# A change to a kernel

A Trainium2 kernel in raw Bass. Each change is traced through the code before it is run; then its result is given, and at the end why.

## The inputs

From the reference program:

~~~python
kernel_name = 'mk_conv_seq_d2_conv_nchw512_56f4fe'
~~~

The reference program's inputs, by name, type and shape:

~~~text
x: float32 [4, 512, 64, 64]
L0_conv_wq: float32 [512, 512]
L0_conv_wk: float32 [512, 512]
L0_conv_wv: float32 [512, 512]
L0_conv_dw_kernel: float32 [1536, 1, 5, 5]
L0_conv_pw_kernel: float32 [1536, 8, 1, 1]
L0_conv_proj_kernel: float32 [512, 1024, 1, 1]
L0_conv_bn_gamma: float32 [512]
L0_conv_bn_beta: float32 [512]
L0_conv_bn_mean: float32 [512]
L0_conv_bn_var: float32 [512]
L1_conv_w_branch: float32 [4, 128, 512]
L1_conv_b_branch: float32 [4, 128]
L1_conv_bn_gamma: float32 [4, 128]
L1_conv_bn_beta: float32 [4, 128]
L1_conv_w_att1: float32 [64, 512]
L1_conv_b_att1: float32 [64]
L1_conv_w_att2: float32 [512, 64]
L1_conv_b_att2: float32 [512]
L1_conv_w_fuse: float32 [512, 512]
L1_conv_b_fuse: float32 [512]
L1_conv_ln_gamma: float32 [512]
L1_conv_ln_beta: float32 [512]
~~~

## The kernel

This version passes the check below. Parts that the changes do not touch are left out, as marked.

~~~python
from contextlib import ExitStack
import concourse.bass as bass
from concourse import mybir
F32 = mybir.dt.float32
ALU = mybir.AluOpType
ACT = mybir.ActivationFunctionType
AX_X = mybir.AxisListType.X
P = 128
B, C, H, W = 4, 512, 64, 64
N = H * W
KT = C // P
HD = 8
HEADS = C // HD
HS = 4
SH = HEADS // HS
CH = 512
NCH = N // CH
CR = CH // W
KS = 5
HALO = KS // 2
TS = 4
# ... lines 22 to 24 left out
TO = H // TS
TT = TO * TO
# ... lines 27 to 29 left out
M = HD * PL
# ... lines 31 to 33 left out
SKIP = TN * PL % P
TURNS = BLOCKS // 4
NG = 3 * HEADS
PARTS = [(0, TG // 2), (TG // 2, 3 * TG // 4), (3 * TG // 4, TG)]
IT = B * HS
TILES = 2 * HS
EPS_ATT, EPS_BN, EPS_LN, EPS_GRAD = 1e-15, 1e-5, 1e-6, 1e-8
# ... lines 41 to 47 stand in the diff
    with ExitStack() as ctx:
        def sb(name, shape):
            return ctx.enter_context(nc.sbuf_tensor(name, shape, F32))
        def sem(name):
            return ctx.enter_context(nc.semaphore(name))
# ... lines 53 to 57 left out
        zeros = sb("zeros", [P, KT * W2])
# ... lines 59 to 62 left out
        stored = sem("prep_stored")
# ... lines 64 to 66 left out
        with nc.Block() as block:
            @block.sync
            def _(sp):
                sp.dma_start(dw_sb[:, :], io["dwT"]).then_inc(loaded, 16)
                sp.dma_start(pw_sb[:, :], io["pwT"]).then_inc(loaded, 16)
                sp.dma_start(sel_sb[:, :, :, :].rearrange("k r o p -> k (r o p)"), io["tap_sel"]).then_inc(loaded, 16)
                sp.dma_start(rep_sb[:, :], io["row_rep"]).then_inc(loaded, 16)
                sp.wait_ge(zeroed, 1)
                for b in range(B):
                    for row in (0, H2 - 1):
                        sp.dma_start(dram["x2"][b].rearrange("m p n -> p m n")[:, :, row * W2:(row + 1) * W2],
                                     zeros[:, 0:KT * W2].rearrange("p (m w) -> p m w", w=W2)).then_inc(stored, 16)
                sp.wait_ge(copied, NP + 3)
                for hs in range(HS):
                    sp.dma_start(dram["taps"][hs],
                                 taps_sb[:, hs * 3 * SH:(hs + 1) * 3 * SH, :].rearrange("p g t -> p (g t)")).then_inc(stored, 16)
                sp.wait_ge(stored, 16 * (2 * B + HS))
            @block.tensor
            def _(pe):
                pe.wait_ge(loaded, 64)
                for n in range(NP):
                    if n >= 8:
                        pe.wait_ge(copied, n - 7)
                    for i in range(2):
                        a, b, oy, ox = points[2 * n + i]
                        cols = [(dx, dx - TS * b + ox) for dx in range(KS) if 0 <= dx - TS * b + ox < TS]
                        for dx, rx in cols:
                            last = nc.tensor.matmul(banks[n % 8][:, i * NG:(i + 1) * NG], sel_sb[:, rx, TS * a + oy, :],
                                                    dw_sb[:, :].rearrange("k (g d) -> k g d", d=KS)[:, :, dx],
                                                    start=(dx == cols[0][0]), stop=(dx == cols[-1][0]))
                    last.then_inc(product, 1)
                for n in range(3):
                    pe.wait_ge(copied, NP + n - 7)
                    nc.tensor.matmul(banks[(NP + n) % 8][:, 0:PC], rep_sb[:, :],
                                     pw_sb[:, n * PC:(n + 1) * PC], start=True, stop=True).then_inc(product, 1)
            @block.vector
            def _(dve):
                nc.vector.memset(zeros[:, :], 0.0).then_inc(zeroed, 1)
                for n in range(NP):
                    dve.wait_ge(product, n + 1)
                    nc.vector.tensor_copy(taps_sb[:, :, 2 * n:2 * n + 2],
                                          banks[n % 8][:, 0:2 * NG].rearrange("p (n g) -> p g n", g=NG)).then_inc(copied, 1)
                for n in range(3):
                    dve.wait_ge(product, NP + n + 1)
                    nc.vector.tensor_copy(
                        taps_sb[:, n * NG // 3:(n + 1) * NG // 3, NTAP:GT],
                        banks[(NP + n) % 8][:, 0:PC].rearrange("p (g o) -> p g o", o=HD)).then_inc(copied, 1)
def attention(nc, banks, io, dram):
    with ExitStack() as ctx:
        def sb(name, shape):
            return ctx.enter_context(nc.sbuf_tensor(name, shape, F32))
        def sem(name):
            return ctx.enter_context(nc.semaphore(name))
        XR = 2
        x_sb = sb("x_sb", [P, XR, KT, CH])
        w_sb = sb("w_sb", [P, KT, 3, P])
# ... lines 123 to 140 left out
        const_loaded = sem("att_const_loaded")
# ... lines 142 to 169 left out
        T_Q, T_K, T_V = range(3)
        FIRST_TURN = NCH
        WRITES = len(PARTS)
        KEY_BANK, VALUE_BANK, SCORE_BANK = banks[3], banks[4], banks[5]
# ... lines 174 to 197 left out
        with nc.Block() as block:
# ... lines 199 to 440 left out
            def _(dve):
# ... lines 442 to 505 left out
                pairs(dve, first, steady, final)
            @block.gpsimd
            def _(pool):
                with pool.Fori(0, IT) as it:
                    with pool.Fori(0, SH // 2) as jj:
                        for par in range(2):
                            pool.wait_ge(taps_loaded, 16 * (it + 1))
                            pool.wait_ge(head_done[par], START + SH // 2 * it + jj)
                            for t in range(3):
                                g = taps[:, :, :].rearrange("p (j t) n -> p j t n", t=3)[:, 2 * jj + par, t, :]
                                tap = g[:, 0:NTAP].rearrange("p (d r) -> p d r", r=PL)[:, :, None, :].to_broadcast(
                                    [P, len(SHIFTS), HD, PL])
                                point = g[:, NTAP:GT][:, None, :, None].to_broadcast([P, len(SHIFTS), HD, PL])
# ... lines 519 to 634 stand in the diff
            return ctx.enter_context(nc.sbuf_tensor(name, shape, F32))
        def sem(name):
            return ctx.enter_context(nc.semaphore(name))
        XR = CR + 2
        feat = sb("feat", [P, NE, N])
        xb = sb("xb", [P, KT, XR * W2])
        dx = sb("dx", [P, 2, XR, W])
        side = sb("side", [P, 2, XR, W])
# ... lines 643 to 650 stand in the diff
        w_fuse = sb("w_fuse", [P, KT, C])
        w_image = sb("w_image", [P, KT, C])
        w_att1 = sb("w_att1", [P, KT, HID])
        w_att2 = sb("w_att2", [HID, C])
        b_att1 = sb("b_att1", [HID, 1])
        vec = sb("edge_vec", [P, len(VEC), KT])
        bn_scale = sb("bn_scale", [P, NE])
        bn_shift = sb("bn_shift", [P, NE])
        z_shift = sb("z_shift", [P, KT])
        row_sum = sb("row_sum", [P, KT])
# ... lines 661 to 664 left out
        mean_w = sb("mean_w", [P, P])
        centred = sb("centred", [P, 2, KT, CH])
        square = sb("square", [P, KT, CH])
# ... lines 668 to 675 stand in the diff
        xb_used = [sem(f"xb_used{k}") for k in range(KT)]
        names = ["side", "vert", "dx", "smooth", "diag", "rows", "sobel_v", "sobel_h", "cross",
                 "squares", "sum", "sum_lap", "edges"]
        done = {n: sem(f"{n}_done") for n in names}
        branched = sem("branched")
        feat_ready = sem("feat_ready")
# ... lines 682 to 688 left out
        fused = sem("fused")
        z_evac = [sem(f"z_evac{m}") for m in range(KT)]
        squared = sem("squared")
        var_ready = sem("var_ready")
        std_ready = sem("std_ready")
        rstd_ready = sem("rstd_ready")
        normed = [sem("normed_v"), sem("normed_p")]
        activated = sem("activated")
        out_ready = sem("out_ready")
        x_out_loaded = [sem(f"x_out_loaded{i}") for i in range(2)]
        stored = [sem(f"out_stored{i}") for i in range(2)]
        Z_BANKS, VAR_BANK = banks[4:8], banks[0]
# ... lines 701 to 749 stand in the diff
                            last = nc.tensor.matmul(Z_BANKS[m][:, :], w_image[:, k, m * P:(m + 1) * P],
                                                    feat[:, k, j * CH:(j + 1) * CH], start=(k == 0), stop=(k == KT - 1))
                        last.then_inc(fused, 1)
                def variance(b, j):
                    pe.wait_ge(std_ready, START + NCH * b + j)
                    for m in range(KT):
                        pe.wait_ge(squared, KT * NCH * b + KT * j + m + 1)
# ... lines 757 to 772 stand in the diff
                                                start=(k == 0), stop=(k == KT - 1))
                    last.then_inc(hidden_mm, 1)
                    pe.wait_ge(hidden_ready, b + 1)
                    for m in range(KT):
                        last = nc.tensor.matmul(banks[2][:, m:m + 1], w_att2[:, m * P:(m + 1) * P], hidden[:, 0:1],
                                                start=True, stop=True)
                    last.then_inc(gate_mm, 1)
# ... lines 780 to 807 stand in the diff
                    act.wait_ge(done["sum"], n)
                    nc.scalar.activation(edge[:, s, 0, :].rearrange("p (r w) -> p r w", w=W), sobel_v[:, s, :, :], ACT.Sqrt,
                                         bias=eps[:, 0:1])
                    act.wait_ge(done["sum_lap"], START + n)
                    nc.scalar.activation(edge[:, s, 3, :].rearrange("p (r w) -> p r w", w=W), lap_sq[:, s, :, :], ACT.Sqrt,
                                         bias=eps[:, 1:2]).then_inc(done["edges"], 1)
                def centre(b, j):
                    act.wait_ge(stored[j % 2], 16 * START + 16 * (NCH // 2) * b + 16 * (j // 2))
                    for m in range(KT):
                        act.wait_ge(fused, START + KT * NCH * b + KT * j + m + 1)
                        if m == 0:
                            act.wait_ge(var_ready, START + NCH * b + j)
                        nc.scalar.activation(square[:, m, :], Z_BANKS[m][:, :], ACT.Square,
                                             bias=z_shift[:, m:m + 1]).then_inc(squared, 1)
                        nc.scalar.activation(centred[:, j % 2, m, :], Z_BANKS[m][:, :], ACT.Identity,
                                             bias=z_shift[:, m:m + 1]).then_inc(z_evac[m], 1)
                def finish(b, j):
                    act.wait_ge(var_ready, START + NCH * b + j + 1)
                    act.wait_ge(rstd_ready, START + NCH * b + j)
                    nc.scalar.activation(std[:, :], VAR_BANK[:, :], ACT.Sqrt, bias=eps[:, 2:3]).then_inc(std_ready, 1)
                    for m in range(KT):
# ... lines 829 to 837 stand in the diff
                            if k >= 1:
                                roots(b, j, k - 1)
                        act.wait_ge(branched, START + KT * NCH * b + KT * j + KT)
                        for e in range(NE):
# ... lines 842 to 847 stand in the diff
                    for m in range(KT):
                        nc.scalar.activation(gate[:, m:m + 1], banks[2][:, m:m + 1], ACT.Sigmoid,
                                             bias=v("b_att2")[:, m:m + 1]).then_inc(gate_ready, 1)
                    for j in range(NCH + 1):
                        if j < NCH:
# ... lines 853 to 882 stand in the diff
                    x = xb[:, k, :].rearrange("p (r w) -> p r w", w=W2)
                    dve.wait_ge(xb_loaded[k], 16 * NCH * b + 16 * j + 16)
                    nc.vector.tensor_tensor(dx[:, s, :, :], x[:, :, 2:W2], x[:, :, 0:W], ALU.subtract).then_inc(done["dx"], 1)
                    dve.wait_ge(done["side"], u + 1)
# ... lines 887 to 894 stand in the diff
                    nc.vector.tensor_tensor(sobel_v[:, s, :, :], smooth[:, s, 2:XR, :], smooth[:, s, 0:CR, :],
                                            ALU.subtract).then_inc(done["sobel_v"], 1)
                    dve.wait_ge(done["rows"], u + 1)
# ... lines 898 to 907 stand in the diff
                    nc.vector.reciprocal(rstd[:, :], std[:, :]).then_inc(rstd_ready, 1)
                    dve.wait_ge(rstd_ready, START + NCH * b + j + 1)
                    for m in (0, 2):
                        dve.wait_ge(z_evac[m], START + NCH * b + j + 1)
                        nc.vector.tensor_tensor(centred[:, j % 2, m, :], centred[:, j % 2, m, :], rstd[:, :],
                                                ALU.mult).then_inc(normed[0], 1)
                def residual(b, j):
                    dve.wait_ge(x_out_loaded[j % 2], 16 * (NCH // 2) * b + 16 * (j // 2) + 16)
                    for m in range(KT):
                        dve.wait_ge(activated, KT * NCH * b + KT * j + m + 1)
# ... lines 918 to 927 stand in the diff
                    nc.vector.tensor_scalar(pooled[:, :], row_sum[:, :], 1.0 / N, None, ALU.mult).then_inc(pooled_ready, 1)
                    dve.wait_ge(gate_ready, KT * (b + 1))
                    for k in range(KT):
                        nc.vector.tensor_scalar(w_image[:, k, :], w_fuse[:, k, :], gate[:, k:k + 1], None,
                                                ALU.mult).then_inc(image_ready, 1)
# ... lines 933 to 938 stand in the diff
                    s = k % 2
                    x = xb[:, k, :].rearrange("p (r w) -> p r w", w=W2)
# ... lines 941 to 948 stand in the diff
                    pool.wait_ge(done["squares"], START + n)
# ... lines 950 to 970 stand in the diff
        "tiles": nc.dram_tensor("tiles_dram", [3, P, PL, TN], F32, kind="Internal").ap(),
        "conv_q": nc.dram_tensor("conv_q_dram", [SH, M, TT], F32, kind="Internal").ap(),
        "att": nc.dram_tensor("att_dram", [B, TILES, P, N], F32, kind="Internal").ap(),
        "x2": nc.dram_tensor("x2_dram", [B, KT, P, H2 * W2], F32, kind="Internal").ap(),
    }
    with ExitStack() as ctx:
# ... lines 977 to 983 stand in the diff
           L1_conv_bn_gamma, L1_conv_bn_beta, L1_conv_w_att1, L1_conv_b_att1, L1_conv_w_att2, L1_conv_b_att2,
           L1_conv_w_fuse, L1_conv_b_fuse, L1_conv_ln_gamma, L1_conv_ln_beta):
# ... lines 986 to 1001 left out
    vectors = [a(L0_conv_bn_gamma), a(L0_conv_bn_beta), a(L0_conv_bn_mean), a(L0_conv_bn_var),
               a(L1_conv_b_branch).reshape(C), a(L1_conv_bn_gamma).reshape(C), a(L1_conv_bn_beta).reshape(C),
# ... lines 1004 to 1022 left out
    feeds, io = {}, {}
    for name, value in arrays.items():
        feeds[f"in_{name}"] = np.ascontiguousarray(value)
        io[name] = nc.dram_tensor(f"in_{name}", value.shape, F32, kind="ExternalInput").ap()
# ... lines 1027 to 1030 left out
~~~

## The check

Each version is built for the chip and then run in the instruction-level simulator with its race detector on. The run must end, and the outputs must be finite and agree with the reference within bounds. A version can fail by a data race, a semaphore race, a deadlock, NaN or inf, wrong values, a read of memory that it has not written, or a refusal by the build. The simulator fills memory that was never written with NaN and refuses most reads of bytes that still belong to an earlier tile. The race detector takes semaphore waits and drains, with what follows from them, as order. Queue order serves between TensorE's matmuls and transposes, except in the row-tile case below; on another engine it does not order a compute instruction's write after an earlier compute instruction's read, whatever the distance. It also counts as data races, when nothing orders them, two engines on one PSUM bank and 32-partition quadrant, reads included; two matmuls from different row tiles of one tiling mode into one bank and quadrant; and two Pool instructions in which different Q7 cores both read or both write the same 16 partitions, the cores being counted from each operand's start partition. A wait on an engine's compute instruction covers its earlier compute instructions. Most reads of SBUF or PSUM bytes last written under another tensor's name are refused, padding included.

## Change 1, to the kernel above

~~~diff
--- before.py
+++ after.py
@@ -41,7 +41,7 @@
 NE = 4
 H2, W2 = H + 2, W + 2
 HID = C // 8
-START = 1
+START = 2
 VEC = ["bn0_gamma", "bn0_beta", "bn0_mean", "bn0_var", "b_branch", "bn1_gamma", "bn1_beta",
        "b_att2", "b_fuse", "ln_gamma", "ln_beta"]
 def prepare(nc, banks, io, dram):
@@ -519,116 +519,6 @@
                                 last = nc.gpsimd.tensor_tensor(
                                     toeplitz[:, par, t, :].rearrange("p (d o r) -> p d o r", o=HD, r=PL), tap, point, ALU.mult)
                             last.then_inc(toeplitz_ready, 1)
-def project(nc, banks, io, dram):
-    with ExitStack() as ctx:
-        def sb(name, shape):
-            return ctx.enter_context(nc.sbuf_tensor(name, shape, F32))
-        def sem(name):
-            return ctx.enter_context(nc.semaphore(name))
-        w_sb = sb("proj_w", [P, TILES, C])
-        att = sb("proj_att", [P, 2, TILES, CH])
-        x_sb = sb("proj_x", [P, 2, KT, CH])
-        x2_sb = sb("proj_x2", [P, 2, KT, CR * W2])
-        vec = sb("proj_vec", [P, len(VEC), KT])
-        scale = sb("proj_scale", [P, KT])
-        root = sb("proj_root", [P, KT])
-        shift = sb("proj_shift", [P, KT])
-        eps = sb("proj_eps", [P, 1])
-        const_loaded = sem("proj_const_loaded")
-        set_up = sem("proj_set_up")
-        rooted = sem("proj_rooted")
-        scaled = sem("proj_scaled")
-        att_loaded = [sem(f"att_loaded{i}") for i in range(2)]
-        res_loaded = [sem(f"res_loaded{i}") for i in range(2)]
-        projected = sem("projected")
-        shifted = sem("shifted")
-        summed = [[sem(f"summed{par}{m}") for m in range(KT)] for par in range(2)]
-        x2_written = [sem(f"x2_written{i}") for i in range(2)]
-        CHUNKS = B * NCH
-        def v(name):
-            return vec[:, VEC.index(name), :]
-        with nc.Block() as block:
-            @block.sync
-            def _(sp):
-                for s in x2_written:
-                    sp.sem_inc(s, 16 * START)
-                sp.dma_start(w_sb[:, :, :].rearrange("p t o -> p (t o)"), io["projT"]).then_inc(const_loaded, 16)
-                sp.dma_start(vec[:, :, :].rearrange("p v m -> p (v m)"), io["vec"]).then_inc(const_loaded, 16)
-                def load(i, par):
-                    c = 2 * i + par
-                    n = (c % NCH) * CH
-                    sp.dma_start(att[:, par, :, :], dram["att"][c // NCH].rearrange("t p n -> p t n")[:, :, bass.ds(n, CH)]
-                                 ).then_inc(att_loaded[par], 16)
-                    sp.dma_start(x_sb[:, par, :, :], io["x"][c // NCH].rearrange("(k p) n -> p k n", p=P)[:, :, bass.ds(n, CH)]
-                                 ).then_inc(res_loaded[par], 16)
-                def store(i, par):
-                    c = 2 * i + par
-                    n = (c % NCH) * (CR * W2) + W2
-                    for m in range(KT):
-                        sp.wait_ge(summed[par][m], START + i + 1)
-                    sp.dma_start(dram["x2"][c // NCH].rearrange("m p n -> p m n")[:, :, bass.ds(n, CR * W2)],
-                                 x2_sb[:, par, :, :]).then_inc(x2_written[par], 16)
-                for par in range(2):
-                    load(0, par)
-                with sp.Fori(0, CHUNKS // 2 - 1) as i:
-                    for par in range(2):
-                        store(i, par)
-                        load(i + 1, par)
-                for par in range(2):
-                    store(CHUNKS // 2 - 1, par)
-                for par in range(2):
-                    sp.wait_ge(x2_written[par], 16 * START + 16 * CHUNKS // 2)
-            @block.tensor
-            def _(pe):
-                pe.wait_ge(const_loaded, 32)
-                with pe.Fori(0, CHUNKS // 2) as i:
-                    for par in range(2):
-                        pe.wait_ge(att_loaded[par], 16 * i + 16)
-                        for m in range(KT):
-                            pe.wait_ge(summed[par][m], START + i)
-                            for k in range(TILES):
-                                last = nc.tensor.matmul(banks[KT * par + m][:, :], w_sb[:, k, m * P:(m + 1) * P],
-                                                        att[:, par, k, :], start=(k == 0), stop=(k == TILES - 1))
-                            last.then_inc(projected, 1)
-            @block.scalar
-            def _(act):
-                act.wait_ge(set_up, 1)
-                nc.scalar.activation(root[:, :], v("bn0_var"), ACT.Sqrt, bias=eps[:, 0:1]).then_inc(rooted, 1)
-                act.wait_ge(scaled, 3)
-                with act.Fori(0, CHUNKS // 2) as i:
-                    for par in range(2):
-                        act.wait_ge(res_loaded[par], 16 * i + 16)
-                        for m in range(KT):
-                            nc.scalar.activation(x_sb[:, par, m, :], x_sb[:, par, m, :], ACT.Identity,
-                                                 bias=shift[:, m:m + 1]).then_inc(shifted, 1)
-            @block.vector
-            def _(dve):
-                for s in summed[0] + summed[1]:
-                    dve.sem_inc(s, START)
-                nc.vector.memset(x2_sb[:, :, :, :].rearrange("p a m n -> p (a m n)"), 0.0)
-                nc.vector.memset(eps[:, :], EPS_BN)
-                dve.wait_ge(const_loaded, 32)
-                nc.vector.tensor_copy(shift[:, :], v("bn0_mean")).then_inc(set_up, 1)
-                dve.wait_ge(rooted, 1)
-                nc.vector.reciprocal(scale[:, :], root[:, :]).then_inc(scaled, 1)
-                dve.wait_ge(scaled, 1)
-                nc.vector.tensor_tensor(scale[:, :], scale[:, :], v("bn0_gamma"), ALU.mult).then_inc(scaled, 1)
-                dve.wait_ge(scaled, 2)
-                nc.vector.tensor_tensor(root[:, :], scale[:, :], shift[:, :], ALU.mult).then_inc(rooted, 1)
-                dve.wait_ge(rooted, 2)
-                nc.vector.tensor_tensor(shift[:, :], v("bn0_beta"), root[:, :], ALU.subtract).then_inc(scaled, 1)
-                with dve.Fori(0, CHUNKS // 2) as i:
-                    for par in range(2):
-                        dve.wait_ge(x2_written[par], 16 * START + 16 * i)
-                        for m in range(KT):
-                            c = KT * 2 * i + KT * par + m
-                            dve.wait_ge(shifted, c + 1)
-                            dve.wait_ge(projected, c + 1)
-                            nc.vector.scalar_tensor_tensor(
-                                out=x2_sb[:, par, m, :].rearrange("p (r w) -> p r w", w=W2)[:, :, 1:W + 1],
-                                in0=banks[KT * par + m][:, :].rearrange("p (r w) -> p r w", w=W), scalar=scale[:, m:m + 1],
-                                in1=x_sb[:, par, m, :].rearrange("p (r w) -> p r w", w=W),
-                                op0=ALU.mult, op1=ALU.add).then_inc(summed[par][m], 1)
 def edges(nc, banks, io, dram, out):
     with ExitStack() as ctx:
         def sb(name, shape):
@@ -643,8 +533,6 @@
         smooth = sb("smooth", [P, 2, XR, W])
         sobel_h = sb("sobel_h", [P, 2, CR, W])
         sobel_v = sb("sobel_v", [P, 2, CR, W])
-        lap = sb("lap", [P, 2, CR, W])
-        diag = sb("diag", [P, 2, CR, W])
         lap_sq = sb("lap_sq", [P, 2, CR, W])
         edge = sb("edge", [P, 2, NE, CH])
         w_branch = sb("w_branch", [P, KT, NE, P])
@@ -668,8 +556,23 @@
         std = sb("std", [P, CH])
         rstd = sb("rstd", [P, CH])
         x_out = sb("x_out", [P, 2, KT, CR * W2])
-        eps = sb("edge_eps", [P, 3])
+        w_proj = sb("w_proj", [P, TILES, C])
+        att, x_res, x2_sb = centred, square, x_out[:, 1, :, :]
+        scale = sb("proj_scale", [P, KT])
+        root = sb("proj_root", [P, KT])
+        shift = sb("proj_shift", [P, KT])
+        eps = sb("edge_eps", [P, 4])
         const_loaded = sem("edge_const_loaded")
+        set_up = sem("proj_set_up")
+        rooted = sem("proj_rooted")
+        scaled = sem("proj_scaled")
+        att_loaded = [sem(f"att_loaded{i}") for i in range(2)]
+        att_used = sem("att_used")
+        res_loaded = sem("res_loaded")
+        projected = sem("projected")
+        shifted = sem("shifted")
+        summed = sem("summed")
+        x2_written = sem("x2_written")
         ready = sem("edge_const_ready")
         mean_ready = sem("mean_ready")
         xb_loaded = [sem(f"xb_loaded{k}") for k in range(KT)]
@@ -701,49 +604,102 @@
         def v(name):
             return vec[:, VEC.index(name), :]
         def before(b, j, k):
-            return KT * NCH * b + KT * j + max(k - 1, 0)
+            return KT * NCH * b + KT * j + k - 1
+        def images(start, edge_maps, fusion):
+            def chunks(b, p, eng):
+                edge_maps(b, p, 0, True)
+                with eng.Fori(1, NCH) as j:
+                    edge_maps(b, p, j, False)
+                if p is not None:
+                    edge_maps(None, p, None, False)
+            def run(eng):
+                start()
+                chunks(None, 0, eng)
+                with eng.Fori(0, B - 1) as b:
+                    chunks(b, b + 1, eng)
+                    fusion(b, b + 1)
+                chunks(B - 1, None, eng)
+                fusion(B - 1, None)
+            return run
         with nc.Block() as block:
             @block.sync
             def _(sp):
-                for s in stored:
-                    sp.sem_inc(s, 16 * START)
-                for dst, src in ((w_branch[:, :, :, :].rearrange("p k e o -> p (k e o)"), io["branchT"]),
-                                 (w_fuse[:, :, :].rearrange("p k o -> p (k o)"), io["fuseT"]),
-                                 (w_att1[:, :, :].rearrange("p k o -> p (k o)"), io["att1T"]),
-                                 (w_att2[:, :], io["att2T"]), (b_att1[:, :], io["b_att1"]),
-                                 (vec[:, :, :].rearrange("p v m -> p (v m)"), io["vec"])):
-                    sp.dma_start(dst, src).then_inc(const_loaded, 16)
+                def start():
+                    for s in stored:
+                        sp.sem_inc(s, 16 * START)
+                    for dst, src in ((vec[:, :, :].rearrange("p v m -> p (v m)"), io["vec"]),
+                                     (w_proj[:, :, :].rearrange("p t o -> p (t o)"), io["projT"]),
+                                     (w_branch[:, :, :, :].rearrange("p k e o -> p (k e o)"), io["branchT"]),
+                                     (w_fuse[:, :, :].rearrange("p k o -> p (k o)"), io["fuseT"]),
+                                     (w_att1[:, :, :].rearrange("p k o -> p (k o)"), io["att1T"]),
+                                     (w_att2[:, :], io["att2T"]), (b_att1[:, :], io["b_att1"])):
+                        sp.dma_start(dst, src).then_inc(const_loaded, 16)
+                    def load_out(b, j):
+                        sp.dma_start(x_out[:, j % 2, :, :],
+                                     dram["x2"][b].rearrange("m p n -> p m n")[:, :, (CR * j + 1) * W2:(CR * j + 1 + CR) * W2]
+                                     ).then_inc(x_out_loaded[j % 2], 16)
+                def maps(b, p, j, first):
+                    if b is not None:
+                        if first:
+                            sp.wait_ge(x2_written, 16 * NCH * (b + 1))
+                        for k in range(KT):
+                            sp.wait_ge(xb_used[k], START + NCH * b + j)
+                            sp.dma_start(xb[:, k, :], dram["x2"][b][k][:, bass.ds(j * (CR * W2), XR * W2)]
+                                         ).then_inc(xb_loaded[k], 16)
+                    if p is None:
+                        return
+                    if j is not None:
+                        c = NCH * p + j
+                        n = bass.ds(j * CH, CH)
+                        if first and b is not None:
+                            for i in range(2):
+                                sp.wait_ge(stored[i], 16 * START + 16 * (NCH // 2) * b)
+                        for i in range(2):
+                            if not first:
+                                sp.wait_ge(*((att_used, c), (projected, KT * c))[i])
+                            sp.dma_start(att[:, i, :, :], dram["att"][p].rearrange("t p n -> p t n")[:, i * KT:(i + 1) * KT, n]
+                                         ).then_inc(att_loaded[i], 16)
+                    if not first:
+                        last = NCH - 1 if j is None else j - 1
+                        sp.wait_ge(summed, KT * NCH * p + KT * (last + 1) + KT)
+                        sp.dma_start(dram["x2"][p].rearrange("m p n -> p m n")[:, :, bass.ds(last * (CR * W2) + W2, CR * W2)],
+                                     x2_sb).then_inc(x2_written, 16)
+                    if j is not None:
+                        sp.dma_start(x_res[:, :, :], io["x"][p].rearrange("(k p) n -> p k n", p=P)[:, :, n]
+                                     ).then_inc(res_loaded, 16)
                 def load_out(b, j):
                     sp.dma_start(x_out[:, j % 2, :, :],
                                  dram["x2"][b].rearrange("m p n -> p m n")[:, :, (CR * j + 1) * W2:(CR * j + 1 + CR) * W2]
                                  ).then_inc(x_out_loaded[j % 2], 16)
-                with sp.Fori(0, B) as b:
-                    with sp.Fori(0, NCH) as j:
-                        for k in range(KT):
-                            sp.wait_ge(xb_used[k], START + NCH * b + j)
-                            sp.dma_start(xb[:, k, :], dram["x2"][b][k][:, bass.ds(j * (CR * W2), XR * W2)]).then_inc(xb_loaded[k], 16)
-                    for j in range(NCH):
-                        if j < 2:
-                            sp.wait_ge(out_ready, START + KT * NCH * b)
-                            load_out(b, j)
+                def fusion(b, p):
+                    sp.wait_ge(out_ready, START + KT * NCH * b)
+                    load_out(b, 0)
+                    if p is not None:
+                        sp.wait_ge(x2_written, 16 * NCH * (p + 1))
+                    load_out(b, 1)
                     for j in range(NCH):
                         sp.wait_ge(out_ready, START + KT * NCH * b + KT * (j + 1))
                         sp.dma_start(out[b].rearrange("(m p) n -> p m n", p=P)[:, :, j * CH:(j + 1) * CH],
                                      centred[:, j % 2, :, :]).then_inc(stored[j % 2], 16)
                         if j + 2 < NCH:
                             load_out(b, j + 2)
+                images(start, maps, fusion)(sp)
                 for i in range(2):
                     sp.wait_ge(stored[i], 16 * START + 16 * B * NCH // 2)
             @block.tensor
             def _(pe):
-                for s in (branched, fused, var_ready):
-                    pe.sem_inc(s, START)
-                pe.wait_ge(ready, 2)
-                for k in range(KT):
-                    last = nc.tensor.matmul(banks[4][:, 0:1], mean_w[:, :], v("b_fuse")[:, k:k + 1],
-                                            start=(k == 0), stop=(k == KT - 1))
-                last.then_inc(mean_ready, 1)
-                def fuse(b, j):
+                def start():
+                    for s in (branched, fused, var_ready):
+                        pe.sem_inc(s, START)
+                    pe.wait_ge(ready, 2)
+                    for k in range(KT):
+                        last = nc.tensor.matmul(banks[4][:, 0:1], mean_w[:, :], v("b_fuse")[:, k:k + 1],
+                                                start=(k == 0), stop=(k == KT - 1))
+                    last.then_inc(mean_ready, 1)
+                    pe.wait_ge(ready, 5)
+                def fuse(b, p, j):
+                    if p is not None and j == 0:
+                        pe.wait_ge(summed, KT * NCH * (p + 1) + KT)
                     for m in range(KT):
                         pe.wait_ge(z_evac[m], START + NCH * b + j)
                         for k in range(KT):
@@ -757,16 +713,44 @@
                         last = nc.tensor.matmul(VAR_BANK[:, :], mean_w[:, :], square[:, m, :],
                                                 start=(m == 0), stop=(m == KT - 1))
                     last.then_inc(var_ready, 1)
-                with pe.Fori(0, B) as b:
-                    with pe.Fori(0, NCH) as j:
-                        pe.wait_ge(std_ready, START + NCH * b)
+                def project(p, j, step):
+                    c = NCH * p + j
+                    i, ms = step // 2, (0, 1) if step % 2 == 0 else (2, 3)
+                    if step % 2 == 0:
+                        pe.wait_ge(att_loaded[i], 16 * c + 16)
+                    for m in ms:
+                        if i == 0:
+                            pe.wait_ge(summed, KT * c + m + 1)
+                        for k in range(KT):
+                            last = nc.tensor.matmul(Z_BANKS[m][:, :], w_proj[:, i * KT + k, m * P:(m + 1) * P],
+                                                    att[:, i, k, :], start=(i == 0 and k == 0), stop=(i == 1 and k == KT - 1))
+                        if i == 1 and m == ms[0]:
+                            last.then_inc(projected, 1)
+                    if i == 0:
+                        if step % 2:
+                            last.then_inc(att_used, 1)
+                    else:
+                        last.then_inc(projected, 1)
+                def maps(b, p, j, first):
+                    if j is None:
+                        return
+                    if b is not None:
+                        if first:
+                            pe.wait_ge(std_ready, START + NCH * b)
+                            if p is not None:
+                                for m in range(KT):
+                                    pe.wait_ge(z_evac[m], START + NCH * b)
                         pe.wait_ge(feat_ready, START + NE * NCH * b + NE * j)
-                        for k in range(KT):
+                    for k in range(KT):
+                        if p is not None:
+                            project(p, j, k)
+                        if b is not None:
                             pe.wait_ge(done["edges"], START + KT * NCH * b + KT * j + k + 1)
                             for e in range(NE):
                                 last = nc.tensor.matmul(banks[e][:, :], w_branch[:, k, e, :], edge[:, k % 2, e, :],
                                                         start=(k == 0), stop=(k == KT - 1))
                             last.then_inc(branched, 1)
+                def fusion(b, p):
                     pe.wait_ge(pooled_ready, b + 1)
                     for k in range(KT):
                         last = nc.tensor.matmul(banks[1][0:HID, 0:1], w_att1[:, k, :], pooled[:, k:k + 1],
@@ -780,28 +764,32 @@
                     pe.wait_ge(image_ready, KT * (b + 1))
                     for j in range(NCH + 1):
                         if j < NCH:
-                            fuse(b, j)
+                            fuse(b, p, j)
                         if j >= 1:
                             variance(b, j - 1)
+                images(start, maps, fusion)(pe)
             @block.scalar
             def _(act):
-                for s in [done["squares"], done["edges"], feat_ready, std_ready] + z_evac:
-                    act.sem_inc(s, START)
-                act.wait_ge(ready, 5)
+                def start():
+                    for s in [done["squares"], done["edges"], feat_ready, std_ready] + z_evac:
+                        act.sem_inc(s, START)
+                    act.wait_ge(set_up, 1)
+                    nc.scalar.activation(root[:, :], v("bn0_var"), ACT.Sqrt, bias=eps[:, 3:4]).then_inc(rooted, 1)
+                    act.wait_ge(scaled, 3)
+                    act.wait_ge(ready, 5)
                 def squares(b, j, k):
                     s = k % 2
                     n = KT * NCH * b + KT * j + k + 1
                     act.wait_ge(branched, START + before(b, j, k))
                     act.wait_ge(done["sum_lap"], START + before(b, j, k))
                     act.wait_ge(done["diag"], n)
-                    nc.scalar.activation(edge[:, s, 2, :].rearrange("p (r w) -> p r w", w=W), diag[:, s, :, :], ACT.Abs)
+                    nc.scalar.activation(edge[:, s, 2, :], edge[:, s, 2, :], ACT.Abs)
                     act.wait_ge(done["sobel_h"], n)
                     nc.scalar.activation(sobel_h[:, s, :, :], sobel_h[:, s, :, :], ACT.Square)
                     nc.scalar.activation(sobel_v[:, s, :, :], sobel_v[:, s, :, :], ACT.Square)
                     act.wait_ge(xb_used[k], START + NCH * b + j + 1)
-                    nc.scalar.activation(lap_sq[:, s, :, :], lap[:, s, :, :], ACT.Square)
-                    nc.scalar.activation(edge[:, s, 1, :].rearrange("p (r w) -> p r w", w=W), lap[:, s, :, :],
-                                         ACT.Abs).then_inc(done["squares"], 1)
+                    nc.scalar.activation(lap_sq[:, s, :, :], edge[:, s, 1, :].rearrange("p (r w) -> p r w", w=W), ACT.Square)
+                    nc.scalar.activation(edge[:, s, 1, :], edge[:, s, 1, :], ACT.Abs).then_inc(done["squares"], 1)
                 def roots(b, j, k):
                     s = k % 2
                     n = KT * NCH * b + KT * j + k + 1
@@ -829,9 +817,10 @@
                         act.wait_ge(normed[m % 2], START + KT // 2 * (NCH * b + j) + m // 2 + 1)
                         nc.scalar.activation(centred[:, j % 2, m, :], centred[:, j % 2, m, :], ACT.Gelu,
                                              scale=v("ln_gamma")[:, m:m + 1], bias=v("ln_beta")[:, m:m + 1]).then_inc(activated, 1)
-                with act.Fori(0, B) as b:
-                    act.wait_ge(fused, START + KT * NCH * b)
-                    with act.Fori(0, NCH) as j:
+                def maps(b, p, j, first):
+                    if b is not None:
+                        if first:
+                            act.wait_ge(fused, START + KT * NCH * b)
                         for k in range(KT + 1):
                             if k < KT:
                                 squares(b, j, k)
@@ -842,6 +831,12 @@
                             nc.scalar.activation(feat[:, e, bass.ds(j * CH, CH)], banks[e][:, :], ACT.Gelu,
                                                  scale=bn_scale[:, e:e + 1], bias=bn_shift[:, e:e + 1],
                                                  accum_out=pool_sum[:, e, bass.ds(j, 1)]).then_inc(feat_ready, 1)
+                    if p is not None and j is not None:
+                        act.wait_ge(res_loaded, 16 * NCH * p + 16 * j + 16)
+                        for m in range(KT):
+                            nc.scalar.activation(x_res[:, m, :], x_res[:, m, :], ACT.Identity,
+                                                 bias=shift[:, m:m + 1]).then_inc(shifted, 1)
+                def fusion(b, p):
                     act.wait_ge(hidden_mm, b + 1)
                     nc.scalar.activation(hidden[:, :], banks[1][0:HID, 0:1], ACT.Gelu, bias=b_att1[:, 0:1]).then_inc(hidden_ready, 1)
                     act.wait_ge(gate_mm, b + 1)
@@ -853,30 +848,44 @@
                             centre(b, j)
                         if j >= 1:
                             finish(b, j - 1)
+                images(start, maps, fusion)(act)
             @block.vector
             def _(dve):
-                for s in [done["cross"], rstd_ready, normed[0], out_ready] + xb_used:
-                    dve.sem_inc(s, START)
-                nc.vector.memset(mean_w[:, :], 1.0 / C).then_inc(ready, 1)
-                nc.vector.memset(eps[:, 0:1], EPS_GRAD)
-                nc.vector.memset(eps[:, 1:2], 2 * EPS_GRAD)
-                nc.vector.memset(eps[:, 2:3], EPS_LN)
-                dve.wait_ge(const_loaded, 96)
-                nc.vector.tensor_scalar(bn_scale[:, :], v("bn1_gamma"), float((1.0 + EPS_BN) ** -0.5), None,
-                                        ALU.mult).then_inc(ready, 1)
-                dve.wait_ge(ready, 2)
-                nc.vector.tensor_tensor(bn_shift[:, :], bn_scale[:, :], v("b_branch"), ALU.mult).then_inc(ready, 1)
-                dve.wait_ge(ready, 3)
-                nc.vector.tensor_tensor(bn_shift[:, :], bn_shift[:, :], v("bn1_beta"), ALU.add).then_inc(ready, 1)
-                dve.wait_ge(mean_ready, 1)
-                nc.vector.tensor_scalar(z_shift[:, :], v("b_fuse"), banks[4][:, 0:1], None, ALU.subtract).then_inc(ready, 1)
-                nc.vector.tensor_reduce(row_sum[:, :], w_fuse[:, :, :], AX_X, ALU.add).then_inc(ready, 1)
-                dve.wait_ge(ready, 6)
-                nc.vector.tensor_scalar(row_sum[:, :], row_sum[:, :], 1.0 / C, None, ALU.mult).then_inc(ready, 1)
-                dve.wait_ge(ready, 7)
-                for k in range(KT):
-                    nc.vector.tensor_scalar(w_fuse[:, k, :], w_fuse[:, k, :], row_sum[:, k:k + 1], None,
-                                            ALU.subtract).then_inc(ready, 1)
+                def start():
+                    for s in [done["cross"], rstd_ready, normed[0], out_ready] + xb_used:
+                        dve.sem_inc(s, START)
+                    nc.vector.memset(mean_w[:, :], 1.0 / C).then_inc(ready, 1)
+                    nc.vector.memset(eps[:, 0:1], EPS_GRAD)
+                    nc.vector.memset(eps[:, 1:2], 2 * EPS_GRAD)
+                    nc.vector.memset(eps[:, 2:3], EPS_LN)
+                    nc.vector.memset(x2_sb, 0.0)
+                    nc.vector.memset(eps[:, 3:4], EPS_BN)
+                    dve.sem_inc(summed, KT)
+                    dve.wait_ge(const_loaded, 112)
+                    nc.vector.tensor_copy(shift[:, :], v("bn0_mean")).then_inc(set_up, 1)
+                    dve.wait_ge(rooted, 1)
+                    nc.vector.reciprocal(scale[:, :], root[:, :]).then_inc(scaled, 1)
+                    dve.wait_ge(scaled, 1)
+                    nc.vector.tensor_tensor(scale[:, :], scale[:, :], v("bn0_gamma"), ALU.mult).then_inc(scaled, 1)
+                    dve.wait_ge(scaled, 2)
+                    nc.vector.tensor_tensor(root[:, :], scale[:, :], shift[:, :], ALU.mult).then_inc(rooted, 1)
+                    dve.wait_ge(rooted, 2)
+                    nc.vector.tensor_tensor(shift[:, :], v("bn0_beta"), root[:, :], ALU.subtract).then_inc(scaled, 1)
+                    nc.vector.tensor_scalar(bn_scale[:, :], v("bn1_gamma"), float((1.0 + EPS_BN) ** -0.5), None,
+                                            ALU.mult).then_inc(ready, 1)
+                    dve.wait_ge(ready, 2)
+                    nc.vector.tensor_tensor(bn_shift[:, :], bn_scale[:, :], v("b_branch"), ALU.mult).then_inc(ready, 1)
+                    dve.wait_ge(ready, 3)
+                    nc.vector.tensor_tensor(bn_shift[:, :], bn_shift[:, :], v("bn1_beta"), ALU.add).then_inc(ready, 1)
+                    dve.wait_ge(mean_ready, 1)
+                    nc.vector.tensor_scalar(z_shift[:, :], v("b_fuse"), banks[4][:, 0:1], None, ALU.subtract).then_inc(ready, 1)
+                    nc.vector.tensor_reduce(row_sum[:, :], w_fuse[:, :, :], AX_X, ALU.add).then_inc(ready, 1)
+                    dve.wait_ge(ready, 6)
+                    nc.vector.tensor_scalar(row_sum[:, :], row_sum[:, :], 1.0 / C, None, ALU.mult).then_inc(ready, 1)
+                    dve.wait_ge(ready, 7)
+                    for k in range(KT):
+                        nc.vector.tensor_scalar(w_fuse[:, k, :], w_fuse[:, k, :], row_sum[:, k:k + 1], None,
+                                                ALU.subtract).then_inc(ready, 1)
                 def stencils(b, j, k):
                     s = k % 2
                     u = KT * NCH * b + KT * j + k
@@ -887,8 +896,9 @@
                     nc.vector.scalar_tensor_tensor(out=smooth[:, s, :, :], in0=x[:, :, 1:W + 1], scalar=2.0, in1=side[:, s, :, :],
                                                    op0=ALU.mult, op1=ALU.add).then_inc(done["smooth"], 1)
                     dve.wait_ge(done["dx"], u + 1)
-                    dve.wait_ge(done["squares"], START + before(b, j, k))
-                    nc.vector.tensor_tensor(diag[:, s, :, :], dx[:, s, 2:XR, :], dx[:, s, 0:CR, :], ALU.subtract).then_inc(done["diag"], 1)
+                    dve.wait_ge(branched, START + before(b, j, k))
+                    maps_of = edge[:, s, :, :].rearrange("p e (r w) -> p e r w", w=W)
+                    nc.vector.tensor_tensor(maps_of[:, 2, :, :], dx[:, s, 2:XR, :], dx[:, s, 0:CR, :], ALU.subtract).then_inc(done["diag"], 1)
                     dve.wait_ge(done["edges"], START + before(b, j, k))
                     nc.vector.tensor_tensor(sobel_h[:, s, :, :], dx[:, s, 2:XR, :], dx[:, s, 0:CR, :], ALU.add).then_inc(done["rows"], 1)
                     dve.wait_ge(done["smooth"], u + 1)
@@ -898,10 +908,10 @@
                     nc.vector.scalar_tensor_tensor(out=sobel_h[:, s, :, :], in0=dx[:, s, 1:XR - 1, :], scalar=2.0,
                                                    in1=sobel_h[:, s, :, :], op0=ALU.mult, op1=ALU.add).then_inc(done["sobel_h"], 1)
                     dve.wait_ge(done["vert"], u + 1)
-                    nc.vector.tensor_tensor(lap[:, s, :, :], lap[:, s, :, :], side[:, s, 1:XR - 1, :], ALU.add).then_inc(done["cross"], 1)
+                    nc.vector.tensor_tensor(maps_of[:, 1, :, :], maps_of[:, 1, :, :], side[:, s, 1:XR - 1, :], ALU.add).then_inc(done["cross"], 1)
                     dve.wait_ge(done["cross"], START + u + 1)
-                    nc.vector.scalar_tensor_tensor(out=lap[:, s, :, :], in0=x[:, 1:XR - 1, 1:W + 1], scalar=-4.0,
-                                                   in1=lap[:, s, :, :], op0=ALU.mult, op1=ALU.add).then_inc(xb_used[k], 1)
+                    nc.vector.scalar_tensor_tensor(out=maps_of[:, 1, :, :], in0=x[:, 1:XR - 1, 1:W + 1], scalar=-4.0,
+                                                   in1=maps_of[:, 1, :, :], op0=ALU.mult, op1=ALU.add).then_inc(xb_used[k], 1)
                 def norm(b, j):
                     dve.wait_ge(std_ready, START + NCH * b + j + 1)
                     dve.wait_ge(normed[1], START + KT // 2 * (NCH * b + j))
@@ -918,10 +928,25 @@
                         y = centred[:, j % 2, m, :].rearrange("p (r w) -> p r w", w=W)
                         nc.vector.tensor_tensor(y, y, x_out[:, j % 2, m, :].rearrange("p (r w) -> p r w", w=W2)[:, :, 1:W + 1],
                                                 ALU.add).then_inc(out_ready, 1)
-                with dve.Fori(0, B) as b:
-                    with dve.Fori(0, NCH) as j:
-                        for k in range(KT):
+                def add_residual(p, last, ms):
+                    c = KT * NCH * p + KT * last
+                    if ms[0] == 0:
+                        dve.wait_ge(x2_written, 16 * NCH * p + 16 * last)
+                    for m in ms:
+                        dve.wait_ge(shifted, c + m + 1)
+                        dve.wait_ge(projected, c + m + 1)
+                        nc.vector.scalar_tensor_tensor(
+                            out=x2_sb[:, m, :].rearrange("p (r w) -> p r w", w=W2)[:, :, 1:W + 1],
+                            in0=Z_BANKS[m][:, :].rearrange("p (r w) -> p r w", w=W), scalar=scale[:, m:m + 1],
+                            in1=x_res[:, m, :].rearrange("p (r w) -> p r w", w=W),
+                            op0=ALU.mult, op1=ALU.add).then_inc(summed, 1)
+                def maps(b, p, j, first):
+                    for k in range(KT):
+                        if b is not None:
                             stencils(b, j, k)
+                        if p is not None and not first and k < 2:
+                            add_residual(p, NCH - 1 if j is None else j - 1, (2 * k, 2 * k + 1))
+                def fusion(b, p):
                     dve.wait_ge(feat_ready, START + NE * NCH * b + NE * NCH)
                     nc.vector.tensor_reduce(row_sum[:, :], pool_sum[:, :, :], AX_X, ALU.add).then_inc(pool_summed, 1)
                     dve.wait_ge(pool_summed, b + 1)
@@ -933,6 +958,7 @@
                     for j in range(NCH):
                         norm(b, j)
                         residual(b, j)
+                images(start, maps, fusion)(dve)
             @block.gpsimd
             def _(pool):
                 def neighbours(b, j, k):
@@ -941,8 +967,8 @@
                     pool.wait_ge(xb_loaded[k], 16 * NCH * b + 16 * j + 16)
                     pool.wait_ge(done["cross"], START + before(b, j, k))
                     nc.gpsimd.tensor_tensor(side[:, s, :, :], x[:, :, 0:W], x[:, :, 2:W2], ALU.add).then_inc(done["side"], 1)
-                    pool.wait_ge(done["squares"], START + before(b, j, k))
-                    nc.gpsimd.tensor_tensor(lap[:, s, :, :], x[:, 0:CR, 1:W + 1], x[:, 2:XR, 1:W + 1], ALU.add).then_inc(done["vert"], 1)
+                    pool.wait_ge(branched, START + before(b, j, k))
+                    nc.gpsimd.tensor_tensor(edge[:, s, 1, :].rearrange("p (r w) -> p r w", w=W), x[:, 0:CR, 1:W + 1], x[:, 2:XR, 1:W + 1], ALU.add).then_inc(done["vert"], 1)
                 def sums(b, j, k):
                     s = k % 2
                     n = KT * NCH * b + KT * j + k + 1
@@ -950,21 +976,25 @@
                     nc.gpsimd.tensor_tensor(sobel_v[:, s, :, :], sobel_v[:, s, :, :], sobel_h[:, s, :, :], ALU.add).then_inc(done["sum"], 1)
                     pool.wait_ge(done["sum"], n)
                     nc.gpsimd.tensor_tensor(lap_sq[:, s, :, :], lap_sq[:, s, :, :], sobel_v[:, s, :, :], ALU.add).then_inc(done["sum_lap"], 1)
-                for s in (done["sum_lap"], normed[1]):
-                    pool.sem_inc(s, START)
-                with pool.Fori(0, B) as b:
-                    with pool.Fori(0, NCH) as j:
-                        for k in range(KT + 1):
-                            if k < KT:
-                                neighbours(b, j, k)
-                            if k >= 1:
-                                sums(b, j, k - 1)
+                def start():
+                    for s in (done["sum_lap"], normed[1]):
+                        pool.sem_inc(s, START)
+                def maps(b, p, j, first):
+                    if b is None:
+                        return
+                    for k in range(KT + 1):
+                        if k < KT:
+                            neighbours(b, j, k)
+                        if k >= 1:
+                            sums(b, j, k - 1)
+                def fusion(b, p):
                     for j in range(NCH):
                         pool.wait_ge(rstd_ready, START + NCH * b + j + 1)
                         for m in (1, 3):
                             pool.wait_ge(z_evac[m], START + NCH * b + j + 1)
                             nc.gpsimd.tensor_tensor(centred[:, j % 2, m, :], centred[:, j % 2, m, :], rstd[:, :],
                                                     ALU.mult).then_inc(normed[1], 1)
+                images(start, maps, fusion)(pool)
 def program(nc, io, out):
     dram = {
         "taps": nc.dram_tensor("taps_dram", [HS, P, 3 * SH * GT], F32, kind="Internal").ap(),
@@ -977,7 +1007,6 @@
         banks = [ctx.enter_context(nc.psum_tensor(f"bank{i}", [P, CH], F32)) for i in range(8)]
         prepare(nc, banks, io, dram)
         attention(nc, banks, io, dram)
-        project(nc, banks, io, dram)
         edges(nc, banks, io, dram, out)
 def kernel(x, L0_conv_wq, L0_conv_wk, L0_conv_wv, L0_conv_dw_kernel, L0_conv_pw_kernel, L0_conv_proj_kernel,
            L0_conv_bn_gamma, L0_conv_bn_beta, L0_conv_bn_mean, L0_conv_bn_var, L1_conv_w_branch, L1_conv_b_branch,
~~~

### Trace

1. The hunks in order.
 - `START` goes from 1 to 2. It touches every `START` wait and `sem_inc`.
 - `project` is removed, with its tensors and semaphores.
 - `lap` and `diag` are removed.
 - `w_proj`, `scale`, `root`, `shift` and a fourth `eps` column are added. `att` aliases `centred`, `x_res` aliases `square`, and `x2_sb` is `x_out[:, 1]`. New semaphores include `att_used`, `summed` and `x2_written`.
 - `before` loses its `max`, and `images` drives each engine.
 - SP: x2 stores, att and x_res loads are woven into the map loop.
 - PE: `project` runs in four steps on banks 4 to 7, and `fuse` waits on `summed`.
 - ACT: `squares` works inside `edge[:, s, 1]` and `edge[:, s, 2]`; the x_res shift is added.
 - DVE: the start-up chain is merged, `stencils` writes into `edge`, and `add_residual` is added.
 - Pool: `vert` goes into `edge[:, s, 1]`.
 - `program` no longer calls `project`.

2. `START` and `before`. With u = KT*NCH*b + KT*j + k, a wait `START + before` needs u-1 completions, so items 0..u-2. Slot s = k % 2 was last used by item u-2, as KT is 4. At u = 0 the value is 1, and `sem_inc(s, START)` gives 2. At u = 4 it needs 3 completions. The last u = 127 needs 126. The count fits two slots. The attention counters sit in lines left out.

3. Space, in bytes per partition.
 - feat 65536, xb 10560, dx + side + smooth 15360, sobel_h + sobel_v + lap_sq 12288, edge 16384: 120128.
 - w_branch, w_fuse, w_image 24576; w_att1, w_att2 3072; mean_w 512: 148288.
 - centred 16384, square 8192, std + rstd 4096, x_out 16896, w_proj 16384: 210240.
 - The printed small tensors (vec 176, and scalars of 4 to 16) and the few in lines 661 to 664 (pool_sum, pooled, hidden, gate) add roughly 500. The Trainium skill (SBUF) gives 224 less 16 KiB, 212992. About 2 KiB remain; the exact total cannot be formed, but no refusal shows.

4. Start-up. Seven DMAs give 112, and DVE waits 112. `set_up` follows the eps memsets, so ACT's wait covers `eps[:, 3:4]`. `scaled` reaches 3 before ACT uses `shift`. The mean matmul into banks[4] is read by the `z_shift` instruction, which makes `ready` 5, and PE does `pe.wait_ge(ready, 5)` before projecting into that bank. Closed.

5. `project` counts. Steps 0 and 1 take i = 0 with m = (0,1) and (2,3); steps 2 and 3 take i = 1. `projected` rises once per m in order, four a chunk. For c = 0, m = 0 PE waits `summed` 1 against the initial 4. For c = 1, m = 0 it waits 5, chunk 0's first sum. For c = 31, m = 3 it waits 128, chunk 30's last. The open groups in banks 4 to 7 share no bank with the branch groups in 0 to 3.

6. Can the interleaving lock? At j = 1 DVE runs stencils k = 0, then residual (0,1), then k = 1, then residual (2,3). Stencil k = 1 needs branched count 4, already made in j = 0. Stencil k = 2 needs count 5, which needs PE project step 0, which needs the sums DVE made after k = 0. SP issues xb and att loads before waiting for `summed`. `shifted` for chunk 0 comes at the end of ACT's j = 0. At `j = None` DVE sums chunk 7 and SP stores it. No cycle.

7. Aliases around fusion. Does the `square` write in `centre` overtake DVE's last read of x_res? ACT waits `fused`, and PE's first `fuse` waits `summed, KT * NCH * (p + 1) + KT`. The same wait frees the Z banks. Are att loads after the output stores? For p = 2, b = 1, SP waits each `stored` for 16*START + 64, the four stores of image 0. For b = 0, the `summed` wait of `j = None` covers chunk 7. Does `load_out(b, 1)` hit an unfinished x2 store? SP waits `x2_written, 16 * NCH * (p + 1)`. The later write of `x2_sb` by DVE follows `residual` through `out_ready`, SP, `att_loaded`, PE and `projected`. Its zero margins survive, because the loaded x2 rows carry zero margins too. Closed.

8. Writers of `edge[:, s, 1]` for item u. Pool waits `branched` for count u-1, so PE has read item u-2. Pool writes and increments `vert`; DVE waits `done["vert"], u + 1`, adds side, increments `cross`, waits it, and writes the Laplacian with `xb_used[k]`. ACT waits `xb_used[k], START + NCH * b + j + 1`. Those cross-engine handoffs are ordered. For `edge[:, s, 2]`, DVE waits `branched`, and ACT waits `done["diag"], n` before one in-place Abs.

9. ACT's own use of slot 1 in `squares`. The lines are
 `nc.scalar.activation(lap_sq[:, s, :, :], edge[:, s, 1, :]..., ACT.Square)` and directly after
 `nc.scalar.activation(edge[:, s, 1, :], edge[:, s, 1, :], ACT.Abs).then_inc(done["squares"], 1)`.
 The first reads the 512 words of `edge[:, s, 1]`; the second, a separate instruction, writes the same words. Does anything order that write after that read? Square has no `then_inc`, and no `act.wait_ge` or drain stands between. The waits on `xb_used`, `sobel_h`, `diag` and `branched` all precede Square, so they cannot imply its completion. ACT's strict FIFO is issue order; the check states that queue order outside TensorE does not order a write after an earlier read. Before the change the read was from `lap` and the write into `edge`, so no overlap existed. The question does not close. It happens at b = 0, j = 0, k = 0, s = 0, and again for every item.

10. Is the finding an artefact of in-place use? Abs reading and writing its own operand is one instruction and raises nothing. The conflict is Square's read against Abs's write. By contrast `lap_sq` reuse is ordered: roots(u-2) increments `edges`, PE waits it and increments `branched`, and ACT waits `branched` before the next write.

11. Anything met earlier? chunks(None, 0) runs only projection, and steps 4 to 6 found its accesses ordered. Later DVE `root` and `shift` overwrites have `scaled` and `rooted` waits. No bank is shared by two engines at once: DVE reads Z_BANKS[m] after `projected`, and PE returns after `summed`.

12. Weighing. Counts, aliases and the pipeline order hold, and space seems to fit with little to spare. The one fault is the unordered read and write of `edge[:, s, 1]` on ACT, present on every schedule from the first image's first map chunk. Values may well come out right in the simulator, but the race detector should report a data race.

Verdict before the run: it fails with a data race (chance of passing: 5 in 100).

### Result

The version passed the check.

## Why change 1 passed

A near version deadlocked:

~~~text
DeadlockException: Deadlock detected!
simulate(): machine quiescent with 44 timeline(s) still parked — deadlock:
  core 0 I-3704: parked on SemWait { wait: SyncWait { sync_type: semaphore, id: 151, ant_name: Some("att_loaded1"), wait_mode: sem_ge_reg, wait_value: None, wait_reg: Some("PE_tmp_3670") }, receive_overhead_ns: 29 }
  core 0 I-4575: parked on SemWait { wait: SyncWait { sync_type: semaphore, id: 154, ant_name: Some("res_loaded"), wait_mode: sem_ge_reg, wait_value: None, wait_reg: Some("Activation_tmp_4572") }, receive_overhead_ns: 8 }
[cut]
~~~

From that version to this one:

~~~diff
--- before.py
+++ after.py
@@ -568,5 +568,5 @@
         scaled = sem("proj_scaled")
         att_loaded = [sem(f"att_loaded{i}") for i in range(2)]
-        att_used = [sem(f"att_used{i}") for i in range(2)]
+        att_used = sem("att_used")
         res_loaded = sem("res_loaded")
         projected = sem("projected")
@@ -657,5 +657,5 @@
                         for i in range(2):
                             if not first:
-                                sp.wait_ge(att_used[i], c)
+                                sp.wait_ge(*((att_used, c), (projected, KT * c))[i])
                             sp.dma_start(att[:, i, :, :], dram["att"][p].rearrange("t p n -> p t n")[:, i * KT:(i + 1) * KT, n]
                                          ).then_inc(att_loaded[i], 16)
@@ -729,5 +729,5 @@
                     if i == 0:
                         if step % 2:
-                            last.then_inc(att_used[0], 1)
+                            last.then_inc(att_used, 1)
                     else:
                         last.then_inc(projected, 1)
~~~

The easiest place to break is the reuse of `att` between chunks. SP must not reload a half before PE has read it, and the semaphore it waits on must really rise.

PE raises `att_used` once a chunk, after step 1 (`if step % 2:` under `i == 0`), when half 0 has been read for all four m. For half 1, `projected` rises four times a chunk in steps 2 and 3. The line `sp.wait_ge(*((att_used, c), (projected, KT * c))[i])` therefore asks at c = 1 for `att_used` 1 and `projected` 4, both reached by chunk 0 alone. At c = 31 it asks for 31 and 124.

The near version waited on `att_used[i]` but incremented only `att_used[0]`. By these lines SP stops before the second load of half 1, since no instruction raises `att_used[1]`; its own entry in the message is cut. PE I-3704 is parked on `att_loaded1`, which that load should raise. Activation I-4575 is parked on `res_loaded`, whose DMA comes later in SP's program. The rule, from the code: every count waited for needs its own increments.

On `edge[:, s, 1, :]`, ACT's Square read and the following in-place Abs write have no wait between them, and the detector accepted them. Neither the message nor the Trainium skill's ScalarE page says why.

On a chip. No chip run of this version is shown, and a pass in the simulator leaves that open.

The trace in hindsight. Step 9 decided the forecast. It took "queue order outside TensorE does not order a write after an earlier read" from the check's text and applied it to `ACT.Square` followed by `ACT.Abs` on `edge[:, s, 1, :]`. The missing wait is real, but the run reported no race. Step 12 called the conflict present on every schedule. Step 10 asked about in-place use and set it aside, without weighing that Abs itself reads the bytes that Square reads before it writes them; step 12 then took the race as the one fault. Whether that is what the detector accepts is not run, and the stated rule and the result disagree here.

Step 6 concluded "No cycle" without quoting `sp.wait_ge(*((att_used, c), (projected, KT * c))[i])`; it assumed the att loads could issue. Counting `last.then_inc(att_used, 1)` once and `projected` four times per chunk would have closed it. Step 5 counted `projected` but never tied it to SP's reload. The sums in step 3, the `summed` counts in step 5 and the alias waits in step 7 recount correctly.

To carry over. When a buffer is loaded in halves, count for each half the increments of the semaphore its reload waits on, at the first reload and the last. Treat an unwaited read followed by an in-place operation on the same ScalarE bytes as uncertain under this checker, not as a sure race.
